# A change to a kernel

A Trainium2 kernel in raw Bass. Each change is traced through the code before it is run; then its result is given, and at the end why.

## The inputs

The reference program's inputs, by name, type and shape:

~~~text
x: float32 [50000, 96]
src: int32 [25000]
dst: int32 [25000]
edge_attr_32: float32 [25000, 32]
edge_attr_96: float32 [25000, 96]
L0_gnn_mW1: float32 [128, 96]
L0_gnn_mb1: float32 [96]
L0_gnn_mW2: float32 [96, 96]
L0_gnn_mb2: float32 [96]
L0_gnn_gW1: float32 [128, 96]
L0_gnn_gb1: float32 [96]
L0_gnn_gW2: float32 [96, 1]
L0_gnn_gb2: float32 [1]
L0_gnn_uW1: float32 [192, 96]
L0_gnn_ub1: float32 [96]
L0_gnn_uW2: float32 [96, 96]
L0_gnn_ub2: float32 [96]
L0_gnn_ln_g: float32 [96]
L0_gnn_ln_b: float32 [96]
L1_gnn_Wq: float32 [96, 96]
L1_gnn_bq: float32 [96]
L1_gnn_Wk: float32 [96, 96]
L1_gnn_bk: float32 [96]
L1_gnn_We: float32 [96, 96]
L1_gnn_be: float32 [96]
L1_gnn_Wv: float32 [96, 96]
L1_gnn_bv: float32 [96]
~~~

## The kernel

This version passes the check below. Parts that the changes do not touch are left out, as marked.

~~~python
from contextlib import ExitStack
import numpy as np
import concourse.bass as bass
from concourse import mybir
P = 128
N, E, D, DE = 50000, 25000, 96, 32
HEADS = 8
HD = D // HEADS
DH = D + HEADS
EJ = 4
EROWS = P * EJ
EGROUPS = -(-E // EROWS)
EFULL = EGROUPS - 1
ETAIL_P = (E - EFULL * EROWS) // EJ
NJ = 8
NROWS = P * NJ
NGROUPS = -(-N // NROWS)
ZJ = 10
ZSTEPS = -(-N // (P * ZJ))
XSLOTS = 4
FIRST = 6
FAR = 1 << 20
BANK = 512
MAGIC = 0x5F3759DF
EPS = 1e-5
F32 = mybir.dt.float32
I32 = mybir.dt.int32
ALU = mybir.AluOpType
ACT = mybir.ActivationFunctionType
assert E % EJ == 0 and EGROUPS == NGROUPS
def sweep(eng, start, stop, front, back, step, slots=2):
    first, last = start + front, stop - back
    last -= (last - first) % slots
    for i in range(start, first):
        step(i, i % slots, False)
    with eng.Fori(first, last - slots + 1, slots) as i:
        for n in range(slots):
            step(i + n if n else i, (first + n) % slots, True)
    for i in range(last, stop):
        step(i, i % slots, False)
def per_slot(i, slot):
    return i * 8 + (16 - 8 * slot)
def per_slot4(i, slot):
    return i * 4 + (16 - 4 * slot)
def build(nc, x, src, dst, ea32, ea96, mW1, mb1, mW2, mb2, gW1, gb1, gW2, gb2, uW1, ub1, uW2, ub2,
          ln_g, ln_b, Wq, bq, Wk, bk, We, be, Wv, bv, ident_c, heads_c, spare_c, bounds_c, out):
    with ExitStack() as ctx:
        def sb(name, shape, dt=F32):
            return ctx.enter_context(nc.sbuf_tensor(name, shape, dt))
        def sem(name):
            return ctx.enter_context(nc.semaphore(name))
        agg_d = nc.dram_tensor("agg_d", [ZSTEPS * P * ZJ, D], F32).ap()
        x1_d = agg_d[0:N, :]
        cont_d = nc.dram_tensor("cont_d", [1, EGROUPS * EROWS + EJ], F32).ap()
        ident = sb("ident", [P, P])
        heads = sb("heads", [D, DH])
        mW1s, gW1s = sb("mW1s", [P, D]), sb("gW1s", [P, D])
        mW2s, gW2c, gW2s = sb("mW2s", [D + 1, D]), sb("gW2c", [D, 1]), sb("gW2s", [D, D])
        uW1x, uW1a, uW2s = sb("uW1x", [D, D]), sb("uW1a", [D, D]), sb("uW2s", [D + 1, D])
# ... lines 60 to 63 left out
        bqs, bks, bes, bvs = sb("bqs", [D, 1]), sb("bks", [D, 1]), sb("bes", [D, 1]), sb("bvs", [DH, 1])
        lng, lnb = sb("lng", [P, D]), sb("lnb", [P, D])
        zeros = sb("zeros", [P, ZJ * D])
        src_i, dst_i, next_i = (sb(n, [P, EGROUPS, EJ], I32) for n in ("src_i", "dst_i", "next_i"))
        group_dst = sb("group_dst", [1, EGROUPS + 1], I32)
        bounds = sb("bounds", [1, 2, NGROUPS], I32)
        counts = sb("counts", [1, 2, EGROUPS])
        pairs = sb("pairs", [1, 2, 2, EGROUPS], I32)
        need = sb("need", [1, 2, 2, EGROUPS], I32)
        need_agg, need_x1 = need[:, :, 0, :], need[:, :, 1, :]
        same = sb("same", [P, EGROUPS, EJ])
        put_at = sb("put_at", [P, EGROUPS, EJ], I32)
        dst_at = sb("dst_at", [P, EGROUPS, EJ], I32)
        rows = sb("rows", [P, EGROUPS * EJ, D])
        BELOW_GROUPS = -(-EGROUPS * NGROUPS // (EJ * D))
        below = (rows[0:1, (EGROUPS - BELOW_GROUPS) * EJ:, :].rearrange("a r f -> a (r f)")[:, 0:EGROUPS * NGROUPS]
                 .rearrange("a (e n) -> a e n", e=EGROUPS))
        x_in = sb("x_in", [P, XSLOTS, NJ * D])
        agg_in = sb("agg_in", [P, 2, NJ * D])
        nT = sb("nT", [D + 1, 2, NJ * P])
        hg, xb, y = (sb(n, [P, 2, NJ * D]) for n in ("hg", "xb", "y"))
        x1o, oo = sb("x1o", [P, 2, NJ * D]), sb("oo", [P, 2, NJ * D])
        bn = sb("bn", [P, 2, NJ, 6])
# ... lines 87 to 89 left out
        ein = sb("ein", [P, XSLOTS, EJ, D + DE])
# ... lines 91 to 96 left out
        seg = sb("seg", [DH, 2, EROWS])
        x1s, fin = (x_in[:, :, k * EJ * D:(k + 1) * EJ * D].rearrange("p s (j f) -> p s j f", j=EJ) for k in range(2))
        x1d = sb("x1d", [P, 2, EJ, D])
        ea = sb("ea", [P, 2, EJ, D])
# ... lines 101 to 109 left out
        ps = ctx.enter_context(nc.psum_tensor("ps", [P, 8, BANK], F32))
        def two_banks(b):
            return ps[:, b:b + 2, 0:EJ * D]
# ... lines 113 to 115 left out
        pads_set = sem("pads_set")
        edge_weights_loaded = sem("edge_weights_loaded")
        weights_loaded, index_loaded = sem("weights_loaded"), sem("index_loaded")
        first_loaded, src_loaded = sem("first_loaded"), sem("src_loaded")
        centre_step = sem("centre_step")
        index_made, same_made, cont_stored = sem("index_made"), sem("same_made"), sem("cont_stored")
        needs_step, needs_made = sem("needs_step"), sem("needs_made")
        weights_made, zeros_stored = sem("weights_made"), sem("zeros_stored")
        xs_gathered = [[sem(f"xs_gathered{t}_{j}") for j in range(EJ)] for t in range(2)]
        ein_loaded = [sem(f"ein_loaded{s}") for s in range(XSLOTS)]
        ein_turned, einT_copied = sem("ein_turned"), sem("einT_copied")
# ... lines 127 to 146 left out
        ea_loaded = [sem("ea_loaded0"), sem("ea_loaded1")]
        cmask_loaded = [sem("cmask_loaded0"), sem("cmask_loaded1")]
        ops_turned, opsT_copied = sem("ops_turned"), sem("opsT_copied")
# ... lines 150 to 154 left out
        cstats_step, croot_step, cnorm_ready = sem("cstats_step"), sem("croot_step"), sem("cnorm_ready")
        fin_made = sem("fin_made")
        out_scattered = [[sem(f"out_scattered{t}_{j}") for j in range(EJ)] for t in range(2)]
        edge_weights = [(ident[:], ident_c), (mW1s[:], mW1), (gW1s[:], gW1), (mW2s[0:D, :], mW2), (gW2c[:], gW2), (uW1a[:], uW1[D:2 * D, :])]
        edge_biases = [(mb1s, mb1), (gb1s, gb1)]
        weights = [(heads, heads_c), (uW1x, uW1[0:D, :]), (Wqs, Wq), (Wks, Wk), (Wes, We)]
        biases = [(ub1s, ub1), (bqs, bq), (bks, bk), (bes, be)]
        EDGE_WEIGHTS = 16 * (len(edge_weights) + len(edge_biases) + 2)
        WEIGHTS = 16 * (len(weights) + len(biases) + 6)
        def slot_total(slot):
            return 16 * len(range(slot, NGROUPS, 2))
        def node_rows(t, g):
            at = min(g * NROWS, N - NROWS) if isinstance(g, int) else g * NROWS
            return t[bass.DynSlice(at, NROWS), :].rearrange("(p j) f -> p (j f)", j=NJ)
        block = ctx.enter_context(nc.Block())
        @block.sync
        def _(sp):
            for a, b, landed in ((0, FIRST, first_loaded), (FIRST, EFULL, src_loaded)):
                sp.dma_start(src_i[:, a:b, :], src[a * EROWS:b * EROWS].rearrange("(g p j) -> p g j", p=P, j=EJ)).then_inc(landed, 16)
            sp.wait_ge(pads_set, 6)
            sp.dma_start(src_i[0:ETAIL_P, EFULL, :], src[EFULL * EROWS:E].rearrange("(p j) -> p j", j=EJ)).then_inc(src_loaded, 16)
            sp.dma_start(dst_i[:, 0:EFULL, :], dst[0:EFULL * EROWS].rearrange("(g p j) -> p g j", p=P, j=EJ)).then_inc(index_loaded, 16)
            sp.dma_start(dst_i[0:ETAIL_P, EFULL, :], dst[EFULL * EROWS:E].rearrange("(p j) -> p j", j=EJ)).then_inc(index_loaded, 16)
            sp.dma_start(next_i[:, 0:EFULL, :], dst[1:EFULL * EROWS + 1].rearrange("(g p j) -> p g j", p=P, j=EJ)).then_inc(index_loaded, 16)
            sp.dma_start(next_i[0:ETAIL_P - 1, EFULL, :], dst[EFULL * EROWS + 1:E - EJ + 1].rearrange("(p j) -> p j", j=EJ)).then_inc(index_loaded, 16)
            sp.dma_start(bounds[:], bounds_c).then_inc(index_loaded, 16)
            sp.dma_start(next_i[ETAIL_P - 1:ETAIL_P, EFULL, 0:EJ - 1], dst[E - EJ + 1:E].rearrange("(a j) -> a j", a=1)).then_inc(index_loaded, 16)
            def edge_step(i, q, inner, zeroing=False):
                s, t = q % 2, (q + 2) % XSLOTS
                if inner or i + 2 < EGROUPS:
                    if inner or i >= 2:
                        sp.wait_ge(ein_turned, i - 1)
                    for j in range(EJ):
                        sp.wait_ge(xs_gathered[s][j], per_slot(i + 2, s))
                    sp.dma_start(ein[:, t, :, 0:D], rows[:, bass.DynSlice(i * EJ + 2 * EJ, EJ), :]).then_inc(ein_loaded[t], 16)
                    if isinstance(i, int) and i + 2 == EFULL:
                        sp.dma_start(ein[0:ETAIL_P, t, :, D:D + DE], ea32[EFULL * EROWS:E, :].rearrange("(p j) f -> p j f", j=EJ)).then_inc(ein_loaded[t], 16)
                    else:
                        sp.dma_start(ein[:, t, :, D:D + DE], ea32[bass.DynSlice(i * EROWS + 2 * EROWS, EROWS), :].rearrange("(p j) f -> p j f", j=EJ)).then_inc(ein_loaded[t], 16)
                if not inner and i == -2:
                    sp.wait_ge(same_made, 1)
                    sp.dma_start(cont_d[:, 0:1], zeros[0:1, 0:1]).then_inc(cont_stored, 16)
                    sp.dma_start(cont_d[:, 1:1 + EGROUPS * EROWS].rearrange("a (g p j) -> (a p) g j", p=P, j=EJ), same[:]).then_inc(cont_stored, 16)
                if inner or -1 <= i < EGROUPS - 1:
                    sp.wait_ge(cont_stored, 32)
                    if inner or i >= 1:
                        sp.wait_ge(scanned, i)
                    sp.dma_start(mask[0:D, 1 - s, :], cont_d[:, bass.DynSlice(i * EROWS + EROWS, EROWS)].broadcast_to([D, EROWS])).then_inc(mask_loaded[1 - s], 16)
                if zeroing:
                    sp.dma_start(agg_d[bass.DynSlice(i * P * ZJ + 2 * P * ZJ, P * ZJ), :].rearrange("(p j) f -> p (j f)", j=ZJ), zeros[:]).then_inc(zeros_stored, 16)
            sweep(sp, -2, ZSTEPS - 2, 4, 0, lambda i, q, inner: edge_step(i, q, inner, True), XSLOTS)
            sweep(sp, ZSTEPS - 2, EGROUPS - 1, 0, 2, edge_step, XSLOTS)
            sp.wait_ge(needs_made, 1)
            def update_step(i, q, inner):
                s = q % 2
                if inner or 0 <= i + 3 < NGROUPS:
                    if inner or i >= 1:
                        sp.wait_ge(xb_made, i)
                    sp.dma_start(x_in[:, (q + 3) % XSLOTS, :], node_rows(x, i + 3)).then_inc(x_loaded[(q + 3) % XSLOTS], 16)
                if inner or 0 <= i + 2 < NGROUPS:
                    if inner or i >= 0:
# ... lines 216 to 234 left out
            def attend_step(i, s, inner):
                if inner or i + 1 < EGROUPS:
                    if inner or i >= 1:
                        sp.wait_ge(ops_turned, i * 3)
                    for j in range(EJ):
                        sp.wait_ge(xd_gathered[1 - s][j], per_slot(i + 1, 1 - s))
                    sp.dma_start(x1d[:, 1 - s, :, :], rows[:, bass.DynSlice(i * EJ + EJ, EJ), :]).then_inc(x1d_loaded[1 - s], 16)
                    if isinstance(i, int) and i + 1 == EFULL:
                        sp.dma_start(ea[0:ETAIL_P, 1 - s, :, :], ea96[EFULL * EROWS:E, :].rearrange("(p j) f -> p j f", j=EJ)).then_inc(ea_loaded[1 - s], 16)
                    else:
                        sp.dma_start(ea[:, 1 - s, :, :], ea96[bass.DynSlice(i * EROWS + EROWS, EROWS), :].rearrange("(p j) f -> p j f", j=EJ)).then_inc(ea_loaded[1 - s], 16)
                if inner or i + 1 < EGROUPS:
                    sp.wait_ge(cont_stored, 32)
                    if inner or i >= 1:
                        sp.wait_ge(cscanned, i)
                    sp.dma_start(mask[:, 1 - s, :], cont_d[:, bass.DynSlice(i * EROWS + EROWS, EROWS)].broadcast_to([DH, EROWS])).then_inc(cmask_loaded[1 - s], 16)
            sweep(sp, -1, EGROUPS - 1, 3, 1, attend_step)
            for j in range(EJ):
# ... lines 253 to 255 left out
        def _(pool):
            def rows_at(index, g, j):
                return bass.IndirectOffsetOnAxis(ap=index[:, g, j:j + 1], axis=0)
            pool.wait_ge(first_loaded, 16)
            for g in range(EGROUPS):
                if g == FIRST:
                    pool.wait_ge(src_loaded, 32)
                if g == EGROUPS - BELOW_GROUPS:
                    pool.wait_ge(needs_step, 6)
                for j in range(EJ):
                    if g >= 2:
                        pool.wait_ge(xs_gathered[g % 2][j], per_slot(g - 2, g % 2))
                    pool.indirect_dma_start(rows[:, g * EJ + j, :], None, x, rows_at(src_i, g, j)).then_inc(xs_gathered[g % 2][j], 16)
            pool.wait_ge(index_made, 2)
            pool.wait_ge(zeros_stored, 16 * ZSTEPS)
            for g in range(EGROUPS):
                pool.wait_ge(agg_copied, g + 1)
                for j in range(EJ):
                    if g >= 2:
                        pool.wait_ge(agg_added[g % 2][j], per_slot(g - 2, g % 2))
                    pool.indirect_dma_start(agg_d, rows_at(put_at, g, j), rows[:, g * EJ + j, :], None,
                                            bounds_check=N - 1, oob_is_err=False).then_inc(agg_added[g % 2][j], 16)
            pool.wait_ge(needs_made, 1)
            for g in range(EGROUPS):
                needs = [pool.value_load(need_x1[0:1, s, g:g + 1], min_val=16, max_val=slot_total(0)) for s in range(2)]
                for j in range(EJ):
                    if g < 2:
                        pool.wait_ge(agg_added[g % 2][j], slot_total(g % 2))
                    else:
                        pool.wait_ge(xd_gathered[g % 2][j], per_slot(g - 2, g % 2))
                for s in range(2):
                    pool.wait_ge(x1_stored[s], needs[s])
                for j in range(EJ):
                    pool.indirect_dma_start(rows[:, g * EJ + j, :], None, x1_d, rows_at(dst_at, g, j)).then_inc(xd_gathered[g % 2][j], 16)
            for s in range(2):
                pool.wait_ge(x1_stored[s], slot_total(s))
            LAG = 8
            for g in range(EGROUPS + LAG):
                if g < EGROUPS:
                    if g >= XSLOTS:
                        pool.wait_ge(ops_turned, 3 * (g - XSLOTS + 1))
                    for j in range(EJ):
                        if g >= 2:
                            pool.wait_ge(x1s_gathered[g % 2][j], per_slot(g - 2, g % 2))
                        pool.indirect_dma_start(x1s[:, g % XSLOTS, j, :], None, x1_d, rows_at(src_i, g, j)).then_inc(x1s_gathered[g % 2][j], 16)
                b = g - LAG
                if b == 0:
                    for s in range(2):
                        pool.wait_ge(out_stored[s], slot_total(s))
                if b >= 0:
                    pool.wait_ge(fin_made, b + 1)
                    for j in range(EJ):
                        if b >= 2:
                            pool.wait_ge(out_scattered[b % 2][j], per_slot(b - 2, b % 2))
                        pool.indirect_dma_start(out, rows_at(put_at, b, j), fin[:, b % XSLOTS, j, :], None,
                                                bounds_check=N - 1, oob_is_err=False).then_inc(out_scattered[b % 2][j], 16)
        @block.tensor
        def _(pe):
            pe.wait_ge(edge_weights_loaded, EDGE_WEIGHTS)
            pe.wait_ge(weights_made, 4)
            def turn(to, of, last=None):
                mmx = pe.transpose(to, of, ident[:, :])
                if last is not None:
                    mmx.then_inc(last, 1)
            def edge_step(i, q, inner):
                s, t = q % 2, (q + 1) % XSLOTS
                if inner or 0 <= i < EGROUPS:
                    pe.wait_ge(einT_copied, i + 1)
                    if inner or i >= 1:
                        pe.wait_ge(gelu_done, i * 2)
                    pe.matmul(ps[0:D, 2, :], mW1s[:, :], einT[:, s, :], start=True, stop=True).then_inc(hidden_summed, 1)
                    pe.matmul(ps[0:D, 3, :], gW1s[:, :], einT[:, s, :], start=True, stop=True).then_inc(hidden_summed, 1)
                if inner or i + 1 < EGROUPS:
                    pe.wait_ge(ein_loaded[t], (i + 1) * 8 + (32 - 8 * t))
                    if inner or i >= 1:
                        pe.wait_ge(einT_copied, i)
                    to = ps[:, 1 - s, :].rearrange("p (c j) -> p j c", j=EJ)
                    for j in range(EJ):
                        turn(to[:, j, :], ein[:, t, j, :], ein_turned if j == EJ - 1 else None)
                if inner or 0 <= i < EGROUPS:
                    pe.wait_ge(gelu_done, i * 2 + 1)
                    if inner or i >= 1:
                        pe.wait_ge(scanned, i)
                    pe.matmul(ps[0:D, 4, :], mW2s[:, :], gm1[:, :], start=True, stop=True).then_inc(message_summed, 1)
                    pe.wait_ge(gelu_done, i * 2 + 2)
                    if inner or i >= 1:
                        pe.wait_ge(tanh_done, i)
                    pe.matmul(ps[0:D, 5, :], gW2s[:, :], gg[:, :], start=True, stop=True).then_inc(gate_summed, 1)
                if inner or i >= 1:
                    pe.wait_ge(scanned, i)
                    if inner or i >= 3:
                        pe.wait_ge(agg_copied, i - 2)
                    of = seg[0:D, 1 - s, :].rearrange("p (c j) -> p j c", j=EJ)
                    for j in range(EJ):
                        m = pe.matmul(ps[:, 6 + (1 - s), j * D:(j + 1) * D], of[:, j, :], uW1a[:, :], start=True, stop=True)
                    m.then_inc(agg_summed, 1)
            sweep(pe, -1, EGROUPS + 1, 4, 2, edge_step, XSLOTS)
            pe.wait_ge(weights_loaded, WEIGHTS)
            pe.wait_ge(weights_made, 7)
            pe.wait_ge(einT_copied, EGROUPS)
            pe.wait_ge(gelu_done, 2 * EGROUPS)
# ... lines 357 to 394 left out
            def attend_step(i, q, inner):
                s = q % 2
                if inner or 0 <= i < EGROUPS:
# ... lines 398 to 402 left out
                    if inner or i >= 1:
                        pe.wait_ge(kq_made, i)
                    pe.matmul(ps[0:D, 4, :], Wqs[:, :], xdT, start=True, stop=True).then_inc(q_summed, 1)
                    if inner or i >= 1:
                        pe.wait_ge(clipped, i)
                    pe.matmul(ps[0:D, 5, :], Wes[:, :], eaT, start=True, stop=True).then_inc(e_summed, 1)
                    if inner or i >= 1:
                        pe.wait_ge(cscanned, i)
                    pe.matmul(ps[0:DH, 6, :], Wvs[:, :], xsT, start=True, stop=True).then_inc(v_summed, 1)
                if inner or i >= 1:
                    pe.wait_ge(cscanned, i)
                    if inner or i >= 2:
                        pe.wait_ge(yc_made, i - 1)
                    of = seg[:, 1 - s, :].rearrange("p (c j) -> p j c", j=EJ)
                    for j in range(EJ):
                        m = pe.transpose(ps[:, 7, j * DH:(j + 1) * DH], of[:, j, :], ident[0:DH, 0:DH])
                    m.then_inc(seg_turned, 1)
                if inner or i + 1 < EGROUPS:
                    for j in range(EJ):
                        pe.wait_ge(x1s_gathered[1 - s][j], per_slot(i + 1, 1 - s))
                    pe.wait_ge(x1d_loaded[1 - s], per_slot(i + 1, 1 - s))
                    pe.wait_ge(ea_loaded[1 - s], per_slot(i + 1, 1 - s))
                    if inner or i >= 0:
                        pe.wait_ge(opsT_copied, i * 3 + 3)
                    for b, (of, t) in enumerate(((x1s, (q + 1) % XSLOTS), (x1d, 1 - s), (ea, 1 - s))):
                        to = ps[0:D, b, :].rearrange("p (c j) -> p j c", j=EJ)
                        for j in range(EJ):
                            turn(to[:, j, :], of[:, t, j, :], ops_turned if j == EJ - 1 else None)
                if inner or 0 <= i < EGROUPS:
                    pe.wait_ge(kqe_made, i + 1)
                    pe.matmul(ps[0:DH, 5, :], heads[:, :], kqe[:, :], start=True, stop=True).then_inc(heads_summed, 1)
            sweep(pe, -1, EGROUPS + 1, 4, 2, attend_step, XSLOTS)
        @block.scalar
        def _(act):
            column = lambda t: t.rearrange("(d a) -> d a", a=1)
            row = lambda t: t.rearrange("(a d) -> a d", a=1)
            for to, of in edge_weights:
                act.dma_start(to, of).then_inc(edge_weights_loaded, 16)
            for to, of in edge_biases:
                act.dma_start(to[:], column(of)).then_inc(edge_weights_loaded, 16)
            act.dma_start(mW2s[D:D + 1, :], row(mb2)).then_inc(edge_weights_loaded, 16)
            act.dma_start(gb2s[:], column(gb2).broadcast_to([D, 1])).then_inc(edge_weights_loaded, 16)
            for to, of in weights:
                act.dma_start(to[:], of).then_inc(weights_loaded, 16)
            for to, of in biases:
                act.dma_start(to[:], column(of)).then_inc(weights_loaded, 16)
            act.dma_start(uW2s[0:D, :], uW2).then_inc(weights_loaded, 16)
            act.dma_start(uW2s[D:D + 1, :], row(ub2)).then_inc(weights_loaded, 16)
            for to, of in ((lng, ln_g), (lnb, ln_b)):
                act.dma_start(to[:], row(of).broadcast_to([P, D])).then_inc(weights_loaded, 16)
            act.wait_ge(pads_set, 6)
            act.dma_start(Wvs[:, 0:D], Wv).then_inc(weights_loaded, 16)
# ... lines 455 to 457 left out
            def edge_step(i, s, inner):
                if inner or i >= 0:
                    act.wait_ge(hidden_summed, i * 2 + 1)
                    if inner or i >= 1:
                        act.wait_ge(message_summed, i)
                    act.activation(gm[:, :], ps[0:D, 2, :], ACT.Gelu, bias=mb1s[:, 0:1]).then_inc(gelu_done, 1)
                    act.wait_ge(hidden_summed, i * 2 + 2)
                    if inner or i >= 1:
                        act.wait_ge(gate_summed, i)
                    act.activation(gg[:, :], ps[0:D, 3, :], ACT.Gelu, bias=gb1s[:, 0:1]).then_inc(gelu_done, 1)
                if inner or i + 1 < EGROUPS:
                    act.wait_ge(ein_turned, i + 2)
                    if inner or i >= 1:
                        act.wait_ge(hidden_summed, i * 2)
                    act.activation(einT[:, 1 - s, :], ps[:, 1 - s, :], ACT.Copy).then_inc(einT_copied, 1)
                if inner or i >= 0:
                    act.wait_ge(gate_summed, i + 1)
                    if inner or i >= 1:
                        act.wait_ge(gated, i)
                    act.activation(gate[:, :], ps[0:D, 5, :], ACT.Tanh, bias=gb2s[:, 0:1], scale=0.5).then_inc(tanh_done, 1)
# ... lines 478 to 496 left out
                def output(a, b):
                    if inner or i >= 5:
                        for j in range(a, b):
                            o = act.activation(oo[:, 1 - s, j * D:(j + 1) * D], x1o[:, 1 - s, j * D:(j + 1) * D], ACT.Identity,
                                               scale=nscale[:, k, 2, j:j + 1])
                        if b == NJ:
                            o.then_inc(out_made, 1)
# ... lines 504 to 544 left out
            sweep(act, -1, EGROUPS + 3, 8, 4, attend_step, XSLOTS)
        @block.vector
        def _(dve):
            dve.memset(src_i[:, EFULL, :], 0).then_inc(pads_set, 1)
            dve.memset(dst_i[:, EFULL, :], FAR).then_inc(pads_set, 1)
            dve.memset(next_i[:, EFULL, :], FAR).then_inc(pads_set, 1)
            dve.memset(zeros[:, :], 0.0).then_inc(pads_set, 1)
            dve.memset(Wvs[:, :], 0.0).then_inc(pads_set, 1)
            dve.memset(bvs[:, :], 1.0).then_inc(pads_set, 1)
            dve.memset(nT[D:D + 1, :, :], 1.0).then_inc(weights_made, 1)
            dve.memset(hidden[0][D:D + 1, :], 1.0).then_inc(weights_made, 1)
            dve.wait_ge(index_loaded, 16 * 6)
            dve.tensor_tensor(same[:, :, :], dst_i[:, :, :], next_i[:, :, :], ALU.is_equal).then_inc(same_made, 1)
            dve.tensor_scalar(dst_at[:, :, :], dst_i[:, :, :], N - 1, None, ALU.min).then_inc(index_made, 1)
            dve.wait_ge(same_made, 1)
            dve.scalar_tensor_tensor(put_at[:, :, :], same[:, :, :], float(FAR), dst_i[:, :, :], ALU.mult, ALU.add).then_inc(index_made, 1)
            dve.wait_ge(pads_set, 6)
            dve.wait_ge(edge_weights_loaded, EDGE_WEIGHTS)
            dve.tensor_scalar(gW2s[:, :], zeros[0:D, 0:D], gW2c[:, 0:1], None, ALU.add).then_inc(weights_made, 1)
            dve.tensor_scalar(mW2s[:, :], mW2s[:, :], 0.5, None, ALU.mult).then_inc(weights_made, 1)
            dve.tensor_scalar(gb2s[:, :], gb2s[:, :], 0.5, None, ALU.mult).then_inc(weights_made, 1)
            wide = [1, EGROUPS, NGROUPS]
            def centre_update():
                dve.wait_ge(weights_loaded, WEIGHTS)
                dve.tensor_scalar(centre[:, :], ident[0:D, 0:D], -1.0 / D, None, ALU.add).then_inc(weights_made, 1)
                dve.tensor_reduce(uW2m[:, 0:1], uW2s[:, :], mybir.AxisListType.X, ALU.add).then_inc(centre_step, 1)
                dve.wait_ge(centre_step, 1)
                dve.tensor_scalar(uW2m[:, 1:2], uW2m[:, 0:1], 1.0 / D, None, ALU.mult).then_inc(centre_step, 1)
                dve.wait_ge(centre_step, 2)
                dve.tensor_scalar(uW2s[:, :], uW2s[:, :], uW2m[:, 1:2], None, ALU.subtract).then_inc(weights_made, 1)
            def needs(part):
                if part == 0:
                    dve.memset(group_dst[:, EGROUPS:], FAR).then_inc(needs_step, 1)
                    dve.tensor_copy(group_dst[:, 0:EGROUPS], dst_i[0:1, :, 0]).then_inc(needs_step, 1)
                    dve.wait_ge(needs_step, 2)
                    dve.tensor_tensor(below[:, :, :], group_dst[:, 0:EGROUPS].unsqueeze(1).broadcast_to(wide),
                                      bounds[:, 0, :].unsqueeze(2).broadcast_to(wide), ALU.is_lt).then_inc(needs_step, 1)
                if part == 2:
                    dve.wait_ge(needs_step, 4)
                    dve.tensor_tensor(below[:, :, :], bounds[:, 1, :].unsqueeze(1).broadcast_to(wide),
                                      group_dst[:, 1:].unsqueeze(2).broadcast_to(wide), ALU.is_le).then_inc(needs_step, 1)
                if part in (1, 3):
                    dve.wait_ge(needs_step, 2 + part)
                    dve.tensor_reduce(counts[:, part // 2, :], below[:, :, :], mybir.AxisListType.X, ALU.add).then_inc(needs_step, 1)
                if part == 3:
                    dve.wait_ge(needs_step, 6)
                    dve.tensor_scalar(pairs[:, 0, :, :], counts[:, :, :], 2.0, 1.0, ALU.max, ALU.add).then_inc(needs_step, 1)
                    dve.tensor_scalar(pairs[:, 1, :, :], counts[:, :, :], 2.0, None, ALU.max).then_inc(needs_step, 1)
                    dve.wait_ge(needs_step, 8)
                    dve.tensor_scalar(pairs[:], pairs[:], 1, None, ALU.arith_shift_right).then_inc(needs_step, 1)
                    dve.wait_ge(needs_step, 9)
                    dve.tensor_scalar(need[:], pairs[:], 16, None, ALU.mult).then_inc(needs_made, 1)
            dve.wait_ge(weights_made, 5)
            def edge_step(i, s, inner):
                if inner or i < EGROUPS:
                    dve.wait_ge(tanh_done, i + 1)
                    dve.wait_ge(message_summed, i + 1)
                    dve.scalar_tensor_tensor(ps[0:D, 4, :], gate[:, :], 1.0, ps[0:D, 4, :], ALU.add, ALU.mult).then_inc(gated, 1)
                    dve.wait_ge(gated, i + 1)
                    dve.wait_ge(mask_loaded[s], per_slot(i, s))
                    if inner or i >= 2:
                        dve.wait_ge(agg_summed, i - 1)
                    if inner or i >= 1:
                        dve.wait_ge(scanned, i)
                    before = seg[0:D, 1 - s, EROWS - 1:EROWS] if inner or i >= 1 else 0.0
                    dve.tensor_tensor_scan(seg[0:D, s, :], mask[0:D, s, :], ps[0:D, 4, :], before, ALU.mult, ALU.add).then_inc(scanned, 1)
                if inner or i >= 1:
                    dve.wait_ge(agg_summed, i)
                    dve.tensor_copy(rows[:, bass.DynSlice(i * EJ - EJ, EJ), :],
                                    ps[:, 6 + (1 - s), 0:EJ * D].rearrange("p (j f) -> p j f", j=EJ)).then_inc(agg_copied, 1)
                if not inner and i < 4:
                    needs(i)
                if not inner and i == 3:
                    centre_update()
# ... lines 619 to 621 left out
            def rows_of(t, s):
                return t[:, s, :].rearrange("p (j f) -> p j f", j=NJ)
# ... lines 624 to 646 left out
            NORM_OPS = 14
            NSTEPS = NORM_OPS + 5
            def root_base(i):
                return i * NSTEPS + 1
# ... lines 651 to 653 left out
                def norm(k):
                    norm_op(k, mdif[:, :, :], sqs[:, :, :], (nv[:, 0:2, :], nv[:, :, :]), nvar[:, :, :],
                            nroot[:, :, :], nhalf[:, :, :], root_step, root_base(i))
# ... lines 657 to 734 left out
                def norm(k):
                    if inner or 2 <= i < EGROUPS + 2:
                        norm_op(k, cdif[:, :], csqs[:, :], (cv[:, :], cv[:, :]), cvar[:, :], croot[:, :],
                                chalf[:, :], croot_step, i * 18 - 33)
# ... lines 739 to 818 left out
_ORDER = ["x", "src", "dst", "edge_attr_32", "edge_attr_96"] + [
# ... lines 820 to 831 left out
def kernel(**inputs):
    import concourse.bacc as bacc
    from concourse.bass_utils import run_bass_kernel_spmd
    nc = bacc.Bacc("TRN2", target_bir_lowering=False, num_devices=1)
    arrays = {f"in_{n}": np.ascontiguousarray(inputs[n]) for n in _ORDER} | shape_constants()
    args = [nc.dram_tensor(n, a.shape, mybir.dt.from_np(a.dtype), kind="ExternalInput").ap() for n, a in arrays.items()]
    out = nc.dram_tensor("out", [N, D], F32, kind="ExternalOutput").ap()
    build(nc, *args, out)
    return run_bass_kernel_spmd(nc, [arrays], core_ids=[0]).results[0]["out"]
~~~

## The check

Each version is built for the chip and then run in the instruction-level simulator with its race detector on. The run must end, and the outputs must be finite and agree with the reference within bounds. A version can fail by a data race, a semaphore race, a deadlock, NaN or inf, wrong values, a read of memory that it has not written, or a refusal by the build. The simulator fills memory that was never written with NaN and refuses most reads of bytes that still belong to an earlier tile. The race detector takes semaphore waits and drains, with what follows from them, as order. Queue order serves between TensorE's matmuls and transposes, except in the row-tile case below; on another engine it does not order a compute instruction's write after an earlier compute instruction's read, whatever the distance. It also counts as data races, when nothing orders them, two engines on one PSUM bank and 32-partition quadrant, reads included; two matmuls from different row tiles of one tiling mode into one bank and quadrant; and two Pool instructions in which different Q7 cores both read or both write the same 16 partitions, the cores being counted from each operand's start partition. A wait on an engine's compute instruction covers its earlier compute instructions. Most reads of SBUF or PSUM bytes last written under another tensor's name are refused, padding included.

## Change 1, to the kernel above

~~~diff
--- before.py
+++ after.py
@@ -11,14 +11,17 @@
 EROWS = P * EJ
 EGROUPS = -(-E // EROWS)
 EFULL = EGROUPS - 1
-ETAIL_P = (E - EFULL * EROWS) // EJ
+ETAIL = E - EFULL * EROWS
+ETAIL_J, ETAIL_P = ETAIL // P, ETAIL % P
+ETILES = EGROUPS * EJ
+TQ = 96
+TFULL, TTAIL = E // P, E % P
 NJ = 8
 NROWS = P * NJ
 NGROUPS = -(-N // NROWS)
 ZJ = 10
 ZSTEPS = -(-N // (P * ZJ))
 XSLOTS = 4
-FIRST = 6
 FAR = 1 << 20
 BANK = 512
 MAGIC = 0x5F3759DF
@@ -27,7 +30,7 @@
 I32 = mybir.dt.int32
 ALU = mybir.AluOpType
 ACT = mybir.ActivationFunctionType
-assert E % EJ == 0 and EGROUPS == NGROUPS
+assert EGROUPS == NGROUPS and 2 * TQ < TFULL < ETILES and ETAIL_P
 def sweep(eng, start, stop, front, back, step, slots=2):
     first, last = start + front, stop - back
     last -= (last - first) % slots
@@ -64,14 +67,13 @@
         bqs, bks, bes, bvs = sb("bqs", [D, 1]), sb("bks", [D, 1]), sb("bes", [D, 1]), sb("bvs", [DH, 1])
         lng, lnb = sb("lng", [P, D]), sb("lnb", [P, D])
         zeros = sb("zeros", [P, ZJ * D])
-        src_i, dst_i, next_i = (sb(n, [P, EGROUPS, EJ], I32) for n in ("src_i", "dst_i", "next_i"))
+        src_i = sb("src_i", [P, EGROUPS, EJ], I32)
         group_dst = sb("group_dst", [1, EGROUPS + 1], I32)
         bounds = sb("bounds", [1, 2, NGROUPS], I32)
         counts = sb("counts", [1, 2, EGROUPS])
         pairs = sb("pairs", [1, 2, 2, EGROUPS], I32)
         need = sb("need", [1, 2, 2, EGROUPS], I32)
         need_agg, need_x1 = need[:, :, 0, :], need[:, :, 1, :]
-        same = sb("same", [P, EGROUPS, EJ])
         put_at = sb("put_at", [P, EGROUPS, EJ], I32)
         dst_at = sb("dst_at", [P, EGROUPS, EJ], I32)
         rows = sb("rows", [P, EGROUPS * EJ, D])
@@ -80,6 +82,9 @@
                  .rearrange("a (e n) -> a e n", e=EGROUPS))
         x_in = sb("x_in", [P, XSLOTS, NJ * D])
         agg_in = sb("agg_in", [P, 2, NJ * D])
+        tile_rows = x_in[0:TQ, :, :].rearrange("q s f -> q (s f)").rearrange("q (n h p) -> q n h p", h=3, p=P)
+        src_r, dst_r, next_r = (tile_rows[:, n].bitcast(I32) for n in range(3))
+        src_f, dst_f, same_f, put_f = (tile_rows[:, n] for n in range(3, 7))
         nT = sb("nT", [D + 1, 2, NJ * P])
         hg, xb, y = (sb(n, [P, 2, NJ * D]) for n in ("hg", "xb", "y"))
         x1o, oo = sb("x1o", [P, 2, NJ * D]), sb("oo", [P, 2, NJ * D])
@@ -116,7 +121,9 @@
         pads_set = sem("pads_set")
         edge_weights_loaded = sem("edge_weights_loaded")
         weights_loaded, index_loaded = sem("weights_loaded"), sem("index_loaded")
-        first_loaded, src_loaded = sem("first_loaded"), sem("src_loaded")
+        first_loaded, src_loaded, ident_loaded = sem("first_loaded"), sem("src_loaded"), sem("ident_loaded")
+        src_cast, src_turned, src_made = sem("src_cast"), sem("src_turned"), sem("src_made")
+        dst_cast, put_cast, dst_turned = sem("dst_cast"), sem("put_cast"), sem("dst_turned")
         centre_step = sem("centre_step")
         index_made, same_made, cont_stored = sem("index_made"), sem("same_made"), sem("cont_stored")
         needs_step, needs_made = sem("needs_step"), sem("needs_made")
@@ -155,7 +162,7 @@
         cstats_step, croot_step, cnorm_ready = sem("cstats_step"), sem("croot_step"), sem("cnorm_ready")
         fin_made = sem("fin_made")
         out_scattered = [[sem(f"out_scattered{t}_{j}") for j in range(EJ)] for t in range(2)]
-        edge_weights = [(ident[:], ident_c), (mW1s[:], mW1), (gW1s[:], gW1), (mW2s[0:D, :], mW2), (gW2c[:], gW2), (uW1a[:], uW1[D:2 * D, :])]
+        edge_weights = [(mW1s[:], mW1), (gW1s[:], gW1), (mW2s[0:D, :], mW2), (gW2c[:], gW2), (uW1a[:], uW1[D:2 * D, :])]
         edge_biases = [(mb1s, mb1), (gb1s, gb1)]
         weights = [(heads, heads_c), (uW1x, uW1[0:D, :]), (Wqs, Wq), (Wks, Wk), (Wes, We)]
         biases = [(ub1s, ub1), (bqs, bq), (bks, bk), (bes, be)]
@@ -169,16 +176,18 @@
         block = ctx.enter_context(nc.Block())
         @block.sync
         def _(sp):
-            for a, b, landed in ((0, FIRST, first_loaded), (FIRST, EFULL, src_loaded)):
-                sp.dma_start(src_i[:, a:b, :], src[a * EROWS:b * EROWS].rearrange("(g p j) -> p g j", p=P, j=EJ)).then_inc(landed, 16)
-            sp.wait_ge(pads_set, 6)
-            sp.dma_start(src_i[0:ETAIL_P, EFULL, :], src[EFULL * EROWS:E].rearrange("(p j) -> p j", j=EJ)).then_inc(src_loaded, 16)
-            sp.dma_start(dst_i[:, 0:EFULL, :], dst[0:EFULL * EROWS].rearrange("(g p j) -> p g j", p=P, j=EJ)).then_inc(index_loaded, 16)
-            sp.dma_start(dst_i[0:ETAIL_P, EFULL, :], dst[EFULL * EROWS:E].rearrange("(p j) -> p j", j=EJ)).then_inc(index_loaded, 16)
-            sp.dma_start(next_i[:, 0:EFULL, :], dst[1:EFULL * EROWS + 1].rearrange("(g p j) -> p g j", p=P, j=EJ)).then_inc(index_loaded, 16)
-            sp.dma_start(next_i[0:ETAIL_P - 1, EFULL, :], dst[EFULL * EROWS + 1:E - EJ + 1].rearrange("(p j) -> p j", j=EJ)).then_inc(index_loaded, 16)
+            def tile_load(to, of, base, landed):
+                sp.dma_start(to[:, 1, :], of[base + TQ * P:base + 2 * TQ * P].rearrange("(q p) -> q p", p=P)).then_inc(landed, 16)
+                sp.dma_start(to[0:TFULL - 2 * TQ, 2, :], of[base + 2 * TQ * P:base + TFULL * P].rearrange("(q p) -> q p", p=P)).then_inc(landed, 16)
+                sp.dma_start(to[TFULL - 2 * TQ:TFULL - 2 * TQ + 1, 2, 0:TTAIL - base], of[base + TFULL * P:E].rearrange("(a p) -> a p", a=1)).then_inc(landed, 16)
+            sp.dma_start(src_r[:, 0, :], src[0:TQ * P].rearrange("(q p) -> q p", p=P)).then_inc(first_loaded, 16)
+            sp.dma_start(dst_r[:, 0, :], dst[0:TQ * P].rearrange("(q p) -> q p", p=P)).then_inc(index_loaded, 16)
+            sp.dma_start(next_r[:, 0, :], dst[1:TQ * P + 1].rearrange("(q p) -> q p", p=P)).then_inc(index_loaded, 16)
+            sp.wait_ge(pads_set, 3)
+            tile_load(src_r, src, 0, src_loaded)
+            tile_load(dst_r, dst, 0, index_loaded)
+            tile_load(next_r, dst, 1, index_loaded)
             sp.dma_start(bounds[:], bounds_c).then_inc(index_loaded, 16)
-            sp.dma_start(next_i[ETAIL_P - 1:ETAIL_P, EFULL, 0:EJ - 1], dst[E - EJ + 1:E].rearrange("(a j) -> a j", a=1)).then_inc(index_loaded, 16)
             def edge_step(i, q, inner, zeroing=False):
                 s, t = q % 2, (q + 2) % XSLOTS
                 if inner or i + 2 < EGROUPS:
@@ -188,15 +197,17 @@
                         sp.wait_ge(xs_gathered[s][j], per_slot(i + 2, s))
                     sp.dma_start(ein[:, t, :, 0:D], rows[:, bass.DynSlice(i * EJ + 2 * EJ, EJ), :]).then_inc(ein_loaded[t], 16)
                     if isinstance(i, int) and i + 2 == EFULL:
-                        sp.dma_start(ein[0:ETAIL_P, t, :, D:D + DE], ea32[EFULL * EROWS:E, :].rearrange("(p j) f -> p j f", j=EJ)).then_inc(ein_loaded[t], 16)
+                        sp.dma_start(ein[:, t, 0:ETAIL_J, D:D + DE], ea32[EFULL * EROWS:TFULL * P, :].rearrange("(j p) f -> p j f", p=P)).then_inc(ein_loaded[t], 16)
+                        sp.dma_start(ein[0:ETAIL_P, t, ETAIL_J, D:D + DE], ea32[TFULL * P:E, :]).then_inc(ein_loaded[t], 16)
                     else:
-                        sp.dma_start(ein[:, t, :, D:D + DE], ea32[bass.DynSlice(i * EROWS + 2 * EROWS, EROWS), :].rearrange("(p j) f -> p j f", j=EJ)).then_inc(ein_loaded[t], 16)
+                        sp.dma_start(ein[:, t, :, D:D + DE], ea32[bass.DynSlice(i * EROWS + 2 * EROWS, EROWS), :].rearrange("(j p) f -> p j f", p=P)).then_inc(ein_loaded[t], 16)
                 if not inner and i == -2:
                     sp.wait_ge(same_made, 1)
                     sp.dma_start(cont_d[:, 0:1], zeros[0:1, 0:1]).then_inc(cont_stored, 16)
-                    sp.dma_start(cont_d[:, 1:1 + EGROUPS * EROWS].rearrange("a (g p j) -> (a p) g j", p=P, j=EJ), same[:]).then_inc(cont_stored, 16)
+                    sp.dma_start(cont_d[:, 1:1 + 2 * TQ * P].rearrange("a (h q p) -> (a q) h p", h=2, p=P), same_f[:, 0:2, :]).then_inc(cont_stored, 16)
+                    sp.dma_start(cont_d[:, 1 + 2 * TQ * P:1 + ETILES * P].rearrange("a (q p) -> (a q) p", p=P), same_f[0:ETILES - 2 * TQ, 2, :]).then_inc(cont_stored, 16)
                 if inner or -1 <= i < EGROUPS - 1:
-                    sp.wait_ge(cont_stored, 32)
+                    sp.wait_ge(cont_stored, 48)
                     if inner or i >= 1:
                         sp.wait_ge(scanned, i)
                     sp.dma_start(mask[0:D, 1 - s, :], cont_d[:, bass.DynSlice(i * EROWS + EROWS, EROWS)].broadcast_to([D, EROWS])).then_inc(mask_loaded[1 - s], 16)
@@ -240,11 +251,12 @@
                         sp.wait_ge(xd_gathered[1 - s][j], per_slot(i + 1, 1 - s))
                     sp.dma_start(x1d[:, 1 - s, :, :], rows[:, bass.DynSlice(i * EJ + EJ, EJ), :]).then_inc(x1d_loaded[1 - s], 16)
                     if isinstance(i, int) and i + 1 == EFULL:
-                        sp.dma_start(ea[0:ETAIL_P, 1 - s, :, :], ea96[EFULL * EROWS:E, :].rearrange("(p j) f -> p j f", j=EJ)).then_inc(ea_loaded[1 - s], 16)
+                        sp.dma_start(ea[:, 1 - s, 0:ETAIL_J, :], ea96[EFULL * EROWS:TFULL * P, :].rearrange("(j p) f -> p j f", p=P)).then_inc(ea_loaded[1 - s], 16)
+                        sp.dma_start(ea[0:ETAIL_P, 1 - s, ETAIL_J, :], ea96[TFULL * P:E, :]).then_inc(ea_loaded[1 - s], 16)
                     else:
-                        sp.dma_start(ea[:, 1 - s, :, :], ea96[bass.DynSlice(i * EROWS + EROWS, EROWS), :].rearrange("(p j) f -> p j f", j=EJ)).then_inc(ea_loaded[1 - s], 16)
+                        sp.dma_start(ea[:, 1 - s, :, :], ea96[bass.DynSlice(i * EROWS + EROWS, EROWS), :].rearrange("(j p) f -> p j f", p=P)).then_inc(ea_loaded[1 - s], 16)
                 if inner or i + 1 < EGROUPS:
-                    sp.wait_ge(cont_stored, 32)
+                    sp.wait_ge(cont_stored, 48)
                     if inner or i >= 1:
                         sp.wait_ge(cscanned, i)
                     sp.dma_start(mask[:, 1 - s, :], cont_d[:, bass.DynSlice(i * EROWS + EROWS, EROWS)].broadcast_to([DH, EROWS])).then_inc(cmask_loaded[1 - s], 16)
@@ -256,17 +268,17 @@
         def _(pool):
             def rows_at(index, g, j):
                 return bass.IndirectOffsetOnAxis(ap=index[:, g, j:j + 1], axis=0)
-            pool.wait_ge(first_loaded, 16)
+            pool.wait_ge(src_made, 1)
             for g in range(EGROUPS):
-                if g == FIRST:
-                    pool.wait_ge(src_loaded, 32)
+                if g == TQ // EJ:
+                    pool.wait_ge(src_made, 2)
                 if g == EGROUPS - BELOW_GROUPS:
-                    pool.wait_ge(needs_step, 6)
+                    pool.wait_ge(needs_step, 5)
                 for j in range(EJ):
                     if g >= 2:
                         pool.wait_ge(xs_gathered[g % 2][j], per_slot(g - 2, g % 2))
                     pool.indirect_dma_start(rows[:, g * EJ + j, :], None, x, rows_at(src_i, g, j)).then_inc(xs_gathered[g % 2][j], 16)
-            pool.wait_ge(index_made, 2)
+            pool.wait_ge(index_made, 3)
             pool.wait_ge(zeros_stored, 16 * ZSTEPS)
             for g in range(EGROUPS):
                 pool.wait_ge(agg_copied, g + 1)
@@ -311,12 +323,26 @@
                                                 bounds_check=N - 1, oob_is_err=False).then_inc(out_scattered[b % 2][j], 16)
         @block.tensor
         def _(pe):
-            pe.wait_ge(edge_weights_loaded, EDGE_WEIGHTS)
-            pe.wait_ge(weights_made, 4)
             def turn(to, of, last=None):
                 mmx = pe.transpose(to, of, ident[:, :])
                 if last is not None:
                     mmx.then_inc(last, 1)
+            def turn_tiles(at, of, parts, last):
+                for h in parts:
+                    n = min(TQ, ETILES - h * TQ)
+                    m = pe.transpose(at[:, h * TQ:h * TQ + n], of[0:n, h, :], ident[0:n, 0:n])
+                m.then_inc(last, 1)
+            pe.wait_ge(ident_loaded, 16)
+            pe.wait_ge(src_cast, 1)
+            turn_tiles(ps[:, 7, :], src_f, (0,), src_turned)
+            pe.wait_ge(src_cast, 2)
+            turn_tiles(ps[:, 7, :], src_f, (1, 2), src_turned)
+            pe.wait_ge(dst_cast, 1)
+            turn_tiles(ps[:, 6, 0:ETILES], dst_f, (0, 1, 2), dst_turned)
+            pe.wait_ge(put_cast, 1)
+            turn_tiles(ps[:, 5, 0:ETILES], put_f, (0, 1, 2), dst_turned)
+            pe.wait_ge(edge_weights_loaded, EDGE_WEIGHTS)
+            pe.wait_ge(weights_made, 4)
             def edge_step(i, q, inner):
                 s, t = q % 2, (q + 1) % XSLOTS
                 if inner or 0 <= i < EGROUPS:
@@ -326,12 +352,11 @@
                     pe.matmul(ps[0:D, 2, :], mW1s[:, :], einT[:, s, :], start=True, stop=True).then_inc(hidden_summed, 1)
                     pe.matmul(ps[0:D, 3, :], gW1s[:, :], einT[:, s, :], start=True, stop=True).then_inc(hidden_summed, 1)
                 if inner or i + 1 < EGROUPS:
-                    pe.wait_ge(ein_loaded[t], (i + 1) * 8 + (32 - 8 * t))
+                    pe.wait_ge(ein_loaded[t], (i + 1) * 8 + (32 - 8 * t) + (0 if inner or i + 1 < EFULL else 16))
                     if inner or i >= 1:
                         pe.wait_ge(einT_copied, i)
-                    to = ps[:, 1 - s, :].rearrange("p (c j) -> p j c", j=EJ)
                     for j in range(EJ):
-                        turn(to[:, j, :], ein[:, t, j, :], ein_turned if j == EJ - 1 else None)
+                        turn(ps[:, 1 - s, j * P:(j + 1) * P], ein[:, t, j, :], ein_turned if j == EJ - 1 else None)
                 if inner or 0 <= i < EGROUPS:
                     pe.wait_ge(gelu_done, i * 2 + 1)
                     if inner or i >= 1:
@@ -340,14 +365,16 @@
                     pe.wait_ge(gelu_done, i * 2 + 2)
                     if inner or i >= 1:
                         pe.wait_ge(tanh_done, i)
+                    if not inner and i == 0:
+                        pe.wait_ge(index_made, 3)
+                        pe.wait_ge(src_made, 2)
                     pe.matmul(ps[0:D, 5, :], gW2s[:, :], gg[:, :], start=True, stop=True).then_inc(gate_summed, 1)
                 if inner or i >= 1:
                     pe.wait_ge(scanned, i)
                     if inner or i >= 3:
                         pe.wait_ge(agg_copied, i - 2)
-                    of = seg[0:D, 1 - s, :].rearrange("p (c j) -> p j c", j=EJ)
                     for j in range(EJ):
-                        m = pe.matmul(ps[:, 6 + (1 - s), j * D:(j + 1) * D], of[:, j, :], uW1a[:, :], start=True, stop=True)
+                        m = pe.matmul(ps[:, 6 + (1 - s), j * D:(j + 1) * D], seg[0:D, 1 - s, j * P:(j + 1) * P], uW1a[:, :], start=True, stop=True)
                     m.then_inc(agg_summed, 1)
             sweep(pe, -1, EGROUPS + 1, 4, 2, edge_step, XSLOTS)
             pe.wait_ge(weights_loaded, WEIGHTS)
@@ -413,21 +440,19 @@
                     pe.wait_ge(cscanned, i)
                     if inner or i >= 2:
                         pe.wait_ge(yc_made, i - 1)
-                    of = seg[:, 1 - s, :].rearrange("p (c j) -> p j c", j=EJ)
                     for j in range(EJ):
-                        m = pe.transpose(ps[:, 7, j * DH:(j + 1) * DH], of[:, j, :], ident[0:DH, 0:DH])
+                        m = pe.transpose(ps[:, 7, j * DH:(j + 1) * DH], seg[:, 1 - s, j * P:(j + 1) * P], ident[0:DH, 0:DH])
                     m.then_inc(seg_turned, 1)
                 if inner or i + 1 < EGROUPS:
                     for j in range(EJ):
                         pe.wait_ge(x1s_gathered[1 - s][j], per_slot(i + 1, 1 - s))
                     pe.wait_ge(x1d_loaded[1 - s], per_slot(i + 1, 1 - s))
-                    pe.wait_ge(ea_loaded[1 - s], per_slot(i + 1, 1 - s))
+                    pe.wait_ge(ea_loaded[1 - s], per_slot(i + 1, 1 - s) + (0 if inner or i + 1 < EFULL else 16))
                     if inner or i >= 0:
                         pe.wait_ge(opsT_copied, i * 3 + 3)
                     for b, (of, t) in enumerate(((x1s, (q + 1) % XSLOTS), (x1d, 1 - s), (ea, 1 - s))):
-                        to = ps[0:D, b, :].rearrange("p (c j) -> p j c", j=EJ)
                         for j in range(EJ):
-                            turn(to[:, j, :], of[:, t, j, :], ops_turned if j == EJ - 1 else None)
+                            turn(ps[0:D, b, j * P:(j + 1) * P], of[:, t, j, :], ops_turned if j == EJ - 1 else None)
                 if inner or 0 <= i < EGROUPS:
                     pe.wait_ge(kqe_made, i + 1)
                     pe.matmul(ps[0:DH, 5, :], heads[:, :], kqe[:, :], start=True, stop=True).then_inc(heads_summed, 1)
@@ -436,6 +461,7 @@
         def _(act):
             column = lambda t: t.rearrange("(d a) -> d a", a=1)
             row = lambda t: t.rearrange("(a d) -> a d", a=1)
+            act.dma_start(ident[:], ident_c).then_inc(ident_loaded, 16)
             for to, of in edge_weights:
                 act.dma_start(to, of).then_inc(edge_weights_loaded, 16)
             for to, of in edge_biases:
@@ -545,19 +571,35 @@
             sweep(act, -1, EGROUPS + 3, 8, 4, attend_step, XSLOTS)
         @block.vector
         def _(dve):
-            dve.memset(src_i[:, EFULL, :], 0).then_inc(pads_set, 1)
-            dve.memset(dst_i[:, EFULL, :], FAR).then_inc(pads_set, 1)
-            dve.memset(next_i[:, EFULL, :], FAR).then_inc(pads_set, 1)
+            dve.memset(src_r[:, 2, :], 0).then_inc(pads_set, 1)
+            dve.memset(dst_r[:, 2, :], FAR).then_inc(pads_set, 1)
+            dve.memset(next_r[:, 2, :], FAR).then_inc(pads_set, 1)
             dve.memset(zeros[:, :], 0.0).then_inc(pads_set, 1)
             dve.memset(Wvs[:, :], 0.0).then_inc(pads_set, 1)
             dve.memset(bvs[:, :], 1.0).then_inc(pads_set, 1)
+            flat = lambda t: t[:, :, :].rearrange("p g j -> p (g j)")
+            dve.wait_ge(first_loaded, 16)
+            dve.tensor_copy(src_f[:, 0, :], src_r[:, 0, :]).then_inc(src_cast, 1)
             dve.memset(nT[D:D + 1, :, :], 1.0).then_inc(weights_made, 1)
+            dve.wait_ge(src_turned, 1)
+            dve.tensor_copy(flat(src_i)[:, 0:TQ], ps[:, 7, 0:TQ]).then_inc(src_made, 1)
+            dve.wait_ge(src_loaded, 48)
+            dve.wait_ge(pads_set, 3)
+            dve.tensor_copy(src_f[:, 1:3, :], src_r[:, 1:3, :]).then_inc(src_cast, 1)
             dve.memset(hidden[0][D:D + 1, :], 1.0).then_inc(weights_made, 1)
-            dve.wait_ge(index_loaded, 16 * 6)
-            dve.tensor_tensor(same[:, :, :], dst_i[:, :, :], next_i[:, :, :], ALU.is_equal).then_inc(same_made, 1)
-            dve.tensor_scalar(dst_at[:, :, :], dst_i[:, :, :], N - 1, None, ALU.min).then_inc(index_made, 1)
+            dve.wait_ge(index_loaded, 16 * 9)
+            dve.tensor_tensor(same_f, dst_r, next_r, ALU.is_equal).then_inc(same_made, 1)
+            dve.tensor_copy(dst_f, dst_r).then_inc(dst_cast, 1)
             dve.wait_ge(same_made, 1)
-            dve.scalar_tensor_tensor(put_at[:, :, :], same[:, :, :], float(FAR), dst_i[:, :, :], ALU.mult, ALU.add).then_inc(index_made, 1)
+            dve.wait_ge(dst_cast, 1)
+            dve.scalar_tensor_tensor(put_f, same_f, float(FAR), dst_f, ALU.mult, ALU.add).then_inc(put_cast, 1)
+            dve.wait_ge(src_turned, 2)
+            dve.tensor_copy(flat(src_i)[:, TQ:ETILES], ps[:, 7, TQ:ETILES]).then_inc(src_made, 1)
+            dve.wait_ge(dst_turned, 1)
+            dve.tensor_scalar(flat(dst_at), ps[:, 6, 0:ETILES], float(N - 1), None, ALU.min).then_inc(index_made, 1)
+            dve.tensor_copy(group_dst[:, 0:EGROUPS], ps[0:1, 6, 0:ETILES].rearrange("a (g j) -> a g j", j=EJ)[:, :, 0]).then_inc(index_made, 1)
+            dve.wait_ge(dst_turned, 2)
+            dve.tensor_copy(flat(put_at), ps[:, 5, 0:ETILES]).then_inc(index_made, 1)
             dve.wait_ge(pads_set, 6)
             dve.wait_ge(edge_weights_loaded, EDGE_WEIGHTS)
             dve.tensor_scalar(gW2s[:, :], zeros[0:D, 0:D], gW2c[:, 0:1], None, ALU.add).then_inc(weights_made, 1)
@@ -575,24 +617,24 @@
             def needs(part):
                 if part == 0:
                     dve.memset(group_dst[:, EGROUPS:], FAR).then_inc(needs_step, 1)
-                    dve.tensor_copy(group_dst[:, 0:EGROUPS], dst_i[0:1, :, 0]).then_inc(needs_step, 1)
-                    dve.wait_ge(needs_step, 2)
+                    dve.wait_ge(index_made, 3)
+                    dve.wait_ge(needs_step, 1)
                     dve.tensor_tensor(below[:, :, :], group_dst[:, 0:EGROUPS].unsqueeze(1).broadcast_to(wide),
                                       bounds[:, 0, :].unsqueeze(2).broadcast_to(wide), ALU.is_lt).then_inc(needs_step, 1)
                 if part == 2:
-                    dve.wait_ge(needs_step, 4)
+                    dve.wait_ge(needs_step, 3)
                     dve.tensor_tensor(below[:, :, :], bounds[:, 1, :].unsqueeze(1).broadcast_to(wide),
                                       group_dst[:, 1:].unsqueeze(2).broadcast_to(wide), ALU.is_le).then_inc(needs_step, 1)
                 if part in (1, 3):
-                    dve.wait_ge(needs_step, 2 + part)
+                    dve.wait_ge(needs_step, 1 + part)
                     dve.tensor_reduce(counts[:, part // 2, :], below[:, :, :], mybir.AxisListType.X, ALU.add).then_inc(needs_step, 1)
                 if part == 3:
-                    dve.wait_ge(needs_step, 6)
+                    dve.wait_ge(needs_step, 5)
                     dve.tensor_scalar(pairs[:, 0, :, :], counts[:, :, :], 2.0, 1.0, ALU.max, ALU.add).then_inc(needs_step, 1)
                     dve.tensor_scalar(pairs[:, 1, :, :], counts[:, :, :], 2.0, None, ALU.max).then_inc(needs_step, 1)
+                    dve.wait_ge(needs_step, 7)
+                    dve.tensor_scalar(pairs[:], pairs[:], 1, None, ALU.arith_shift_right).then_inc(needs_step, 1)
                     dve.wait_ge(needs_step, 8)
-                    dve.tensor_scalar(pairs[:], pairs[:], 1, None, ALU.arith_shift_right).then_inc(needs_step, 1)
-                    dve.wait_ge(needs_step, 9)
                     dve.tensor_scalar(need[:], pairs[:], 16, None, ALU.mult).then_inc(needs_made, 1)
             dve.wait_ge(weights_made, 5)
             def edge_step(i, s, inner):
~~~

### Trace

1. Hunks in order.
 - Constants: ETAIL = 424, ETAIL_J = 3, ETAIL_P = 40, ETILES = 196, TQ = 96, TFULL = 195, TTAIL = 40; FIRST goes.
 - Buffers: `dst_i`, `next_i`, `same` go; seven views of `x_in` arrive (`src_r` to `put_f`, each [96, 3, 128]).
 - Seven new semaphores; `ident` leaves `edge_weights` for `ident_loaded`.
 - sync: index loads by rows of 128 edges, `cont_d` stored by two DMAs plus the zero, edge attributes as (j p), the tail split in two.
 - gpsimd: waits on `src_made`, `needs_step` 5, `index_made` 3.
 - tensor: `turn_tiles` into banks 7, 6, 5; every strided "(c j)" view becomes contiguous; tail waits gain 16.
 - scalar: the `ident` DMA first.
 - vector: casts, PSUM copies, `group_dst` from bank 6, renumbered `needs`.

2. View shapes. `x_in` holds 4 × 768 = 3072 fp32 per partition; "(n h p)" with h=3, p=128 gives 384 each, so n = 8 and indices 0 to 6 are legal. Each view stays in the `x_in` tensor, so no foreign name is read. The assert reads 192 < 195 < 196 and 40 nonzero: it holds.

3. Are all bytes of the integer views written before the casts? Row h=0 takes 96·128 values. `tile_load` with base 0 fills h=1 from 12288 to 24576, h=2 rows 0 to 2 from 24576 to 24960, and row 3 columns 0 to 39. For `next_r`, base 1 gives 12289 to 24577, 24577 to 24961, then 24961 to 25000, 39 values into columns 0 to 38. The rest of h=2 comes from the memsets of `src_r[:, 2, :]` (0) and of the other two (FAR), over all 96 partitions. The DMAs over h=2 follow `sp.wait_ge(pads_set, 3)`, and those memsets are DVE's first three increments. Covered.

4. Load counts. `index_loaded`: two h=0 loads, 3 + 3 tile loads, bounds: 9, against `16 * 9`. `src_loaded`: 3, against 48. `first_loaded`: 1. Edge weights: five matrices, two biases, `mb2`, `gb2` make 9, and `EDGE_WEIGHTS` is 16·(5+2+2). The counts agree.

5. Who orders `ident` for DVE's `centre_update`, now that `edge_weights_loaded` no longer includes it? DVE waits `src_turned` 1, raised by a PE transpose that follows `pe.wait_ge(ident_loaded, 16)`. The order follows through that chain.

6. Transposes. h=0 and h=1 take [96, 128] with `ident[0:96, 0:96]` into 96 columns; h=2 has n = min(96, 4) = 4, giving columns 192 to 195. Output is `ps[p, q]` = edge q·128+p, fp32 in and out, 196 columns within one bank. The Trainium skill's PSUM page says a transpose writes the input dtype, and these integers, at most 2^21, are exact in fp32. Row tiles: all begin at partition 0; the four-row ones use the same row position in different banks, so two row tiles of one mode never meet in a bank.

7. Can PE write bank 7 while DVE reads it? PE's second burst waits `src_cast` 2, DVE's cast placed after the copy of `ps[:, 7, 0:TQ]`. A wait on that cast covers the earlier copy. The second copy waits `src_turned` 2, after which PE writes only banks 6 and 5. Bank 6 is read after `dst_turned` 1 while PE is in bank 5; bank 5 after `dst_turned` 2.

8. Can the edge phase enter banks 5 to 7 too early? `pe.wait_ge(weights_made, 4)` needs gW2s and mW2s. The nT and hidden memsets supply only 2, and `gW2s` is issued after the `put_at` copy. All index reads therefore precede edge step -1, before the added waits at i == 0.

9. DVE read-after-write. `put_f` waits `same_made` 1 and `dst_cast` 1; `same_f` needs only loads. The integer to fp32 casts are made by VectorE, and the outputs `src_i`, `dst_at`, `put_at`, `group_dst` are 4-byte SBUF writes. VectorE may read PSUM, with one PSUM input each. All start at partition 0. No illegal operand appears.

10. Startup cycle? DVE casts src, PE turns it, DVE copies; DVE then needs only SP loads, PE turns and, before `gW2s`, the edge weights that scalar loads. SP waits `pads_set` 3 and then, at i = -2, `xs_gathered`, which the pool feeds after `src_made` 1. Group 24 waits `src_made` 2, which depends on neither pool nor SP's edge loop. Groups 0 to 23 read tiles 0 to 95, exactly the first copy. No cycle forms.

11. `needs` numbering. memset 1; first compare 2; part 1 waits 2, gives 3; part 2 waits 3, gives 4; part 3 waits 4, gives 5; pairs 6 and 7; shift waits 7, gives 8; `need` waits 8. The pool's wait of 5 before group 42 covers the last read of `below`. `group_dst[g]` takes column 4g of bank 6 at partition 0, edge 512g, and `index_made` 3 precedes its read.

12. Continuity. `cont_d` 1 to 24577 gets [96, 2, 128] as (h q p); 24577 to 25089 gets 4 rows. Position e+1 holds same(e). Masks read at most 25088 values, and the waits of 48 match three DMAs. Edge 24999 sits in row 3, column 39, where next is FAR, so the padding starts a fresh segment. Padded put is 2·FAR, beyond `bounds_check`.

13. Edge order. `ein[p, t, j]` is edge j·128+p, turned to column j·128+p; the scan is in edge order; `seg[..., j*P:(j+1)*P]` returns partition p, tile j, matching `rows[:, g*4+j, :]`, `put_at`, `dst_at`, `src_i`. The attend transposes change the same way, and `ea` too. Printed readers agree; `update_step` works on nodes and parts of it are unseen.

14. Tail of ein. Group 48 has t = 0. Each earlier group adds 32, so its normal threshold is 384+32 = 416; with three DMAs, 432, which is 416+16. PE's sweep: first 3, last 48 trimmed to 47; i = 47 is plain Python, so the 16 applies; inner i+1 reaches only 47. SP's second sweep: 38 to 46 inner, then 46 and 47 plain; 46+2 = 48 takes the tail branch. Slot 0 partitions 40 to 127 of j=3 keep finite data of group 44, written before.

15. Tail of ea. per_slot(48, 0) = 400 = 25 loads; plus 16 gives 416, with 26 increments. SP's attend sweep: first 2, last 46; i = 47 is plain. The count meets.

16. Does `x_in` reuse race? SP's node loads follow `needs_made`, after all DVE index work. DVE had waited `src_turned` 2 and `dst_turned` 2, so PE's reads are covered. The DMA readers of `same_f` are covered by SP's own `cont_stored` 48. Nothing is left open there.

17. Forecast. The riskiest new access is the index scratch inside `x_in`, closed by `sp.wait_ge(needs_made, 1)` with the turned waits; next the bank 7 copies, closed by `src_cast` 2. No printed line yields a fault, so a pass is expected, with residual doubt over left-out lines.

Verdict before the run: it passes the check (chance of passing: 85 in 100).

### Result

The version passed the check. It also gave the right result on a Trainium2 chip.

## Why change 1 passed

A near version failed with a data race:

~~~text
PsumBankConflict: PSUM bank conflict (core 0): DVE READ(ps) and the earlier PE WRITE(ps) both use PSUM bank 6, partitions 0-31, and nothing orders them: the earlier instruction is PE instruction #8 and engine DVE is only synchronized with PE instructions through #6.
Prior Instruction I-6387 :  PE Matmult out=[dt.float32@ps_set+3364:[[4096, 128], [1, 96]]] in=[dt.float32@ident_set:[[128, 96], [1, 96]], dt.float32@x_in_set+2432:[[3072, 96], [1, 128]]] start_tensor_calc=True stop_tensor_calc=True is_transpose=True tile_size=(128, 128) tile_position=(0, 0) 
[cut]
~~~

From that version to this one:

~~~diff
--- before.py
+++ after.py
@@ -341,5 +341,5 @@
             turn_tiles(ps[:, 6, 0:ETILES], dst_f, (0, 1, 2), dst_turned)
             pe.wait_ge(put_cast, 1)
-            turn_tiles(ps[:, 6, ETILES:2 * ETILES], put_f, (0, 1, 2), dst_turned)
+            turn_tiles(ps[:, 5, 0:ETILES], put_f, (0, 1, 2), dst_turned)
             pe.wait_ge(edge_weights_loaded, EDGE_WEIGHTS)
             pe.wait_ge(weights_made, 4)
@@ -366,4 +366,7 @@
                     if inner or i >= 1:
                         pe.wait_ge(tanh_done, i)
+                    if not inner and i == 0:
+                        pe.wait_ge(index_made, 3)
+                        pe.wait_ge(src_made, 2)
                     pe.matmul(ps[0:D, 5, :], gW2s[:, :], gg[:, :], start=True, stop=True).then_inc(gate_summed, 1)
                 if inner or i >= 1:
@@ -371,7 +374,4 @@
                     if inner or i >= 3:
                         pe.wait_ge(agg_copied, i - 2)
-                    if not inner and i == 1:
-                        pe.wait_ge(index_made, 3)
-                        pe.wait_ge(src_made, 2)
                     for j in range(EJ):
                         m = pe.matmul(ps[:, 6 + (1 - s), j * D:(j + 1) * D], seg[0:D, 1 - s, j * P:(j + 1) * P], uW1a[:, :], start=True, stop=True)
@@ -600,5 +600,5 @@
             dve.tensor_copy(group_dst[:, 0:EGROUPS], ps[0:1, 6, 0:ETILES].rearrange("a (g j) -> a g j", j=EJ)[:, :, 0]).then_inc(index_made, 1)
             dve.wait_ge(dst_turned, 2)
-            dve.tensor_copy(flat(put_at), ps[:, 6, ETILES:2 * ETILES]).then_inc(index_made, 1)
+            dve.tensor_copy(flat(put_at), ps[:, 5, 0:ETILES]).then_inc(index_made, 1)
             dve.wait_ge(pads_set, 6)
             dve.wait_ge(edge_weights_loaded, EDGE_WEIGHTS)
~~~

The easiest place to break is PSUM hand-off between PE and DVE at startup. PE turns the destination tiles into bank 6, raises `dst_turned` to 1, and goes on to the `put_f` tiles as soon as `put_cast` is 1. DVE meanwhile reads bank 6 for `dst_at` and `group_dst`, knowing only `dst_turned` 1. What keeps this right is `turn_tiles(ps[:, 5, 0:ETILES], put_f, (0, 1, 2), dst_turned)`, with the matching read of `ps[:, 5, 0:ETILES]` after `dst_turned` 2: the two engines are in different banks.

The near version wrote `ps[:, 6, ETILES:2 * ETILES]`. Its message names a PE write at offset 3364, which is 3072 (bank 6) + 196 + 96, the h=1 put tile. Counting transposes, src gives #1 to #3, dst #4 to #6, put #7 to #9, so "only synchronized with PE instructions through #6" is `dst_turned` 1 and #8 is that tile. The DVE read is not named; likely it is the `dst_at` or the `group_dst` copy. The columns were disjoint. The rule is in the check's text, and the Trainium skill's PSUM page agrees: a collision goes by bank and quadrant, not by address.

Bank 5 in turn is free for the edge phase because PE waits `weights_made` 4, whose fourth increment DVE issues after the `put_at` copy.

The trace in hindsight. Step 7 decided it: "Bank 6 is read after `dst_turned` 1 while PE is in bank 5" is exactly what the near version lacked. Step 8 closes the later reuse of banks 5 to 7 through `weights_made` 4. Step 17 ranks the `x_in` scratch first and the bank 7 copies next, and does not list the hand-off in banks 6 and 5; all three are closed by lines quoted in the trace. The recounts hold: 432 for the tail of `ein`, 416 for the tail of `ea`, 8 `needs_step` increments, 9 index loads. The result settles the doubt kept in steps 13 and 17 about the partly unseen `update_step` and other left-out lines for the simulated run, and the separate chip run gave the right result.

To carry over. When startup transposes borrow PSUM banks, check for each wait on a partial count which bank and quadrant TensorE writes next: a VectorE read in that bank and quadrant conflicts when nothing orders the two, even if the columns are disjoint.
